# Earlier hand-overs between phases: Q/K loads inside the spill loop, expert blocks started before the second routing pass ends, and residual adds spread among the scatters

A Trainium2 kernel in raw Bass, reviewed for correctness before it was run.

## The reference

~~~python
import numpy as np
import jax
import jax.numpy as jnp
def _softmax(x, axis=-1):
    return jax.nn.softmax(x, axis=axis)
def _gelu(x):
    return jax.nn.gelu(x, approximate=True)
def _silu(x):
    return jax.nn.silu(x)
def _sigmoid(x):
    return jax.nn.sigmoid(x)
def _layernorm(x, axis=-1, eps=1e-05):
    m = jnp.mean(x, axis=axis, keepdims=True)
    v = jnp.var(x, axis=axis, keepdims=True)
    return (x - m) / jnp.sqrt(v + eps)
def _scatter_add(tgt, idx, src, axis=0):
    return tgt.at[idx].add(src)
def _segment_sum(src, seg, n):
    return jax.ops.segment_sum(src, seg, n)
kernel_name = 'mk_seq_preln_d1_jaxref_r8_15c86d'
def setup_inputs(seed: int=0):
    np.random.seed(seed)
    _w = jnp.asarray
    def _L0_attn_setup():
        import jax, jax.numpy as jnp
        import numpy as np
        DIM = 128
        DIM_INNER = 192
        BATCH = 4
        SEQ = 512
        def log_g(x):
            return jnp.where(x >= 0, jnp.log(jax.nn.relu(x) + 0.5), -jax.nn.softplus(-x))
        def associative_scan_log(log_coeffs, log_values):
            a_star = jnp.cumsum(log_coeffs, axis=1)
            log_h0_plus_b = jax.lax.cumlogsumexp(log_values - a_star, axis=1)
            return a_star + log_h0_plus_b
        def _reference_tuple_inner(x, W_hg, b_hg, W_out, b_out, h0):
            seq_len = x.shape[1]
            hg = jnp.einsum('bsd,ed->bse', x, W_hg) + b_hg
            hidden, gate = jnp.split(hg, 2, axis=-1)
            log_coeffs = -jax.nn.softplus(gate)
            log_z = -jax.nn.softplus(-gate)
            log_values = log_z + log_g(hidden)
            prev_log_hidden = jnp.broadcast_to(log_g(h0)[None, None, :], (x.shape[0], 1, h0.shape[0]))
            log_values = jnp.concatenate([prev_log_hidden, log_values], axis=1)
            log_coeffs = jnp.pad(log_coeffs, ((0, 0), (1, 0), (0, 0)))
            log_out = associative_scan_log(log_coeffs, log_values)
            out = jnp.exp(log_out[:, -seq_len:])
            next_hidden = out[:, -1:]
            next_log_hidden = log_out[:, -1:]
            y = jnp.einsum('bsd,ed->bse', out, W_out) + b_out
            return (y, next_hidden, next_log_hidden)
        key = jax.random.key(seed)
        ks = jax.random.split(key, 6)
        s_in = 1.0 / np.sqrt(DIM)
        s_out = 1.0 / np.sqrt(DIM_INNER)
        return {'x': jax.random.normal(ks[0], (BATCH, SEQ, DIM), jnp.float32), 'W_hg': jax.random.normal(ks[1], (2 * DIM_INNER, DIM), jnp.float32) * s_in, 'b_hg': jnp.zeros((2 * DIM_INNER,), jnp.float32), 'W_out': jax.random.normal(ks[2], (DIM, DIM_INNER), jnp.float32) * s_out, 'b_out': jnp.zeros((DIM,), jnp.float32), 'h0': jax.random.normal(ks[3], (DIM_INNER,), jnp.float32)}
    _L0_attn_in = _L0_attn_setup()
    def _L0_ffn_setup():
        import jax, jax.numpy as jnp
        import numpy as np
        B, S, D, H, E, F, K = (2, 128, 128, 16, 8, 512, 2)
        EPS = 1e-05
        def _layernorm(x, g, b):
            mu = jnp.mean(x, axis=-1, keepdims=True)
            var = jnp.mean(jnp.square(x - mu), axis=-1, keepdims=True)
            return (x - mu) * jax.lax.rsqrt(var + EPS) * g + b
        key = jax.random.key(seed)
        ks = jax.random.split(key, 12)
        w = lambda k, shape: jax.random.normal(k, shape, dtype=jnp.float32) * 0.02
        return {'x': jax.random.normal(ks[0], (B, S, D), dtype=jnp.float32), 'ln1_g': jnp.ones((D,), jnp.float32), 'ln1_b': jnp.zeros((D,), jnp.float32), 'ln2_g': jnp.ones((D,), jnp.float32), 'ln2_b': jnp.zeros((D,), jnp.float32), 'Wq': w(ks[1], (D, D)), 'Wk': w(ks[2], (D, D)), 'Wv': w(ks[3], (D, D)), 'Wo': w(ks[4], (D, D)), 'Wg': w(ks[5], (D, E)), 'W1': w(ks[6], (E, D, F)), 'b1': jnp.zeros((E, F), jnp.float32), 'W2': w(ks[7], (E, F, D)), 'b2': jnp.zeros((E, D), jnp.float32)}
    _L0_ffn_in = _L0_ffn_setup()
    _d = {'L0_attn_x': _L0_attn_in['x'], 'L0_attn_W_hg': _L0_attn_in['W_hg'], 'L0_attn_b_hg': _L0_attn_in['b_hg'], 'L0_attn_W_out': _L0_attn_in['W_out'], 'L0_attn_b_out': _L0_attn_in['b_out'], 'L0_attn_h0': _L0_attn_in['h0'], 'L0_ffn_ln1_g': _L0_ffn_in['ln1_g'], 'L0_ffn_ln1_b': _L0_ffn_in['ln1_b'], 'L0_ffn_ln2_g': _L0_ffn_in['ln2_g'], 'L0_ffn_ln2_b': _L0_ffn_in['ln2_b'], 'L0_ffn_Wq': _L0_ffn_in['Wq'], 'L0_ffn_Wk': _L0_ffn_in['Wk'], 'L0_ffn_Wv': _L0_ffn_in['Wv'], 'L0_ffn_Wo': _L0_ffn_in['Wo'], 'L0_ffn_Wg': _L0_ffn_in['Wg'], 'L0_ffn_W1': _L0_ffn_in['W1'], 'L0_ffn_b1': _L0_ffn_in['b1'], 'L0_ffn_W2': _L0_ffn_in['W2'], 'L0_ffn_b2': _L0_ffn_in['b2']}
    _x0 = _d['L0_attn_x']
    _d['L0_attn_x'] = jax.random.normal(jax.random.fold_in(jax.random.key(seed), 1), (32, 256, 128), dtype=_x0.dtype)
    del _x0
    return _d
def reference(L0_attn_x, L0_attn_W_hg, L0_attn_b_hg, L0_attn_W_out, L0_attn_b_out, L0_attn_h0, L0_ffn_ln1_g, L0_ffn_ln1_b, L0_ffn_ln2_g, L0_ffn_ln2_b, L0_ffn_Wq, L0_ffn_Wk, L0_ffn_Wv, L0_ffn_Wo, L0_ffn_Wg, L0_ffn_W1, L0_ffn_b1, L0_ffn_W2, L0_ffn_b2):
    def _L0_attn_ref(x, W_hg, b_hg, W_out, b_out, h0):
        import jax, jax.numpy as jnp
        import numpy as np
        DIM = 128
        DIM_INNER = 192
        BATCH = 4
        SEQ = 512
        def log_g(x):
            return jnp.where(x >= 0, jnp.log(jax.nn.relu(x) + 0.5), -jax.nn.softplus(-x))
        def associative_scan_log(log_coeffs, log_values):
            a_star = jnp.cumsum(log_coeffs, axis=1)
            log_h0_plus_b = jax.lax.cumlogsumexp(log_values - a_star, axis=1)
            return a_star + log_h0_plus_b
        def _reference_tuple_inner(x, W_hg, b_hg, W_out, b_out, h0):
            seq_len = x.shape[1]
            hg = jnp.einsum('bsd,ed->bse', x, W_hg) + b_hg
            hidden, gate = jnp.split(hg, 2, axis=-1)
            log_coeffs = -jax.nn.softplus(gate)
            log_z = -jax.nn.softplus(-gate)
            log_values = log_z + log_g(hidden)
            prev_log_hidden = jnp.broadcast_to(log_g(h0)[None, None, :], (x.shape[0], 1, h0.shape[0]))
            log_values = jnp.concatenate([prev_log_hidden, log_values], axis=1)
            log_coeffs = jnp.pad(log_coeffs, ((0, 0), (1, 0), (0, 0)))
            log_out = associative_scan_log(log_coeffs, log_values)
            out = jnp.exp(log_out[:, -seq_len:])
            next_hidden = out[:, -1:]
            next_log_hidden = log_out[:, -1:]
            y = jnp.einsum('bsd,ed->bse', out, W_out) + b_out
            return (y, next_hidden, next_log_hidden)
        return _reference_tuple_inner(x, W_hg, b_hg, W_out, b_out, h0)[0]
    def _L0_ffn_ref(x, ln1_g, ln1_b, ln2_g, ln2_b, Wq, Wk, Wv, Wo, Wg, W1, b1, W2, b2):
        import jax, jax.numpy as jnp
        import numpy as np
        B, S, D, H, E, F, K = (2, 128, 128, 16, 8, 512, 2)
        EPS = 1e-05
        def _layernorm(x, g, b):
            mu = jnp.mean(x, axis=-1, keepdims=True)
            var = jnp.mean(jnp.square(x - mu), axis=-1, keepdims=True)
            return (x - mu) * jax.lax.rsqrt(var + EPS) * g + b
        Bb, Ss, Dd = x.shape
        Dh = Dd // H
        h = _layernorm(x, ln1_g, ln1_b)
        q = (h @ Wq).reshape(Bb, Ss, H, Dh)
        k = (h @ Wk).reshape(Bb, Ss, H, Dh)
        v = (h @ Wv).reshape(Bb, Ss, H, Dh)
        scores = jnp.einsum('bqhd,bkhd->bhqk', q, k) / jnp.sqrt(jnp.float32(Dh))
        attn = jax.nn.softmax(scores, axis=-1)
        ctx = jnp.einsum('bhqk,bkhd->bqhd', attn, v).reshape(Bb, Ss, Dd)
        x = x + ctx @ Wo
        m = _layernorm(x, ln2_g, ln2_b)
        xt = m.reshape(-1, Dd)
        T = xt.shape[0]
        probs = jax.nn.softmax(xt @ Wg, axis=-1)
        wts, idx = jax.lax.top_k(probs, K)
        wts = wts / jnp.sum(wts, axis=-1, keepdims=True)
        h1 = jax.nn.gelu(jnp.einsum('td,edf->etf', xt, W1) + b1[:, None, :])
        ye = jnp.einsum('etf,efd->etd', h1, W2) + b2[:, None, :]
        sel = ye[idx, jnp.arange(T)[:, None], :]
        moe_out = jnp.sum(wts[..., None] * sel, axis=1).reshape(Bb, Ss, Dd)
        return x + moe_out
    x = L0_attn_x
    x = x + _L0_attn_ref(_layernorm(x, axis=-1), L0_attn_W_hg, L0_attn_b_hg, L0_attn_W_out, L0_attn_b_out, L0_attn_h0)
    x = x + _L0_ffn_ref(_layernorm(x, axis=-1), L0_ffn_ln1_g, L0_ffn_ln1_b, L0_ffn_ln2_g, L0_ffn_ln2_b, L0_ffn_Wq, L0_ffn_Wk, L0_ffn_Wv, L0_ffn_Wo, L0_ffn_Wg, L0_ffn_W1, L0_ffn_b1, L0_ffn_W2, L0_ffn_b2)
    return x
_drawn_inputs = setup_inputs
def setup_inputs(seed=0):
    import zlib
    import numpy as np
    out = dict(_drawn_inputs(seed))
    spreads = {'L0_attn_b_hg': (0.0, 0.1),
     'L0_attn_b_out': (0.0, 0.1),
     'L0_ffn_ln1_g': (1.0, 0.6),
     'L0_ffn_ln1_b': (0.0, 0.8),
     'L0_ffn_ln2_g': (1.0, 0.6),
     'L0_ffn_ln2_b': (0.0, 0.8),
     'L0_ffn_b1': (0.0, 0.8),
     'L0_ffn_b2': (0.0, 0.28)}
    factors = {'L0_attn_h0': 3.165,
     'L0_ffn_Wq': 8.0,
     'L0_ffn_Wk': 8.0,
     'L0_ffn_Wv': 3.4,
     'L0_ffn_Wo': 3.972,
     'L0_ffn_W1': 3.478,
     'L0_ffn_W2': 3.185}
    for name, (base, spread) in spreads.items():
        noise = np.random.default_rng([zlib.crc32(name.encode()), seed]).standard_normal(out[name].shape)
        drawn = base * np.exp(spread * noise) if base else spread * noise
        out[name] = jnp.asarray(drawn.astype(out[name].dtype))
    for name, factor in factors.items():
        out[name] = (out[name] * factor).astype(out[name].dtype)
    return out
~~~

## The kernel before

This version passed the check below.

Parts that the change does not touch are left out, as marked.

~~~python
from contextlib import ExitStack
import numpy as np
import concourse.bass as bass
from concourse import mybir
ALU = mybir.AluOpType
ACT = mybir.ActivationFunctionType
AX = mybir.AxisListType
F32 = mybir.dt.float32
F16 = mybir.dt.float16
I32 = mybir.dt.int32
U32 = mybir.dt.uint32
P = 128
D = 128
NB, SL = 32, 256
T = NB * SL
NT = T // P
NG = NT // 4
NO = NT // 8
DI = 192
HC = DI // 2
HK = 64
NCH = DI // HK
H, DH = 16, 8
NE, F = 8, 512
FC = F // P
BS = 256
SEQ0 = [0, NB // 2, NB]
TILE0 = [q * SL // P for q in SEQ0]
GRP0 = [q // 2 for q in SEQ0]
OCT0 = [q // 4 for q in SEQ0]
BLK0 = [0]
for q0, q1 in zip(SEQ0, SEQ0[1:]):
    BLK0.append(BLK0[-1] + -(-(2 * (q1 - q0) * SL // BS + NE - 1) // 4) * 4)
NBLK = BLK0[-1]
HN, HBLK = TILE0[1], BLK0[1]
EPS = 1e-5
MUL = 32.0
BIG = 3.0e38
C_ID = 0
C_TRI = C_ID + P
C_KEY = C_TRI + P
C_END = C_KEY + NE
def constants():
# ... lines 44 to 46 left out
    c[:, C_KEY:C_KEY + NE] = NE - np.arange(NE)
    blocks = np.arange(NBLK, dtype=np.float32)[None]
    edge = np.zeros((4, 4, 2, SL), np.float16)
    edge[:, :, 1, :] = MUL
    return c, edge.reshape(4, -1), blocks
def layer_kernel(nc, x, w_hg, b_hg, w_out, b_out, h0, g1, be1, g2, be2, wq, wk, wv, wo, wg, w1, b1,
                 w2, b2, const, const_sel, const_blk, out):
    x_tok = x.rearrange("b (m p) d -> p (b m) d", p=P)
    out_tok = out.rearrange("b (m p) d -> p (b m) d", p=P)
    xs = nc.dram_tensor("expert_in", (NBLK * BS, 2 * D), F16, kind="Internal").ap()
    ys = nc.dram_tensor("expert_out", (NBLK * BS, D), F32, kind="Internal").ap()
    hl_dram = nc.dram_tensor("qk_parts", (NB, P, 4, SL), F16, kind="Internal").ap()
    ctx = ExitStack()
    with ctx:
        def sb(name, shape, dt=F32):
            return ctx.enter_context(nc.sbuf_tensor(name, shape, dt))
        def sem(name):
            return ctx.enter_context(nc.semaphore(name))
        bank = [ctx.enter_context(nc.psum_tensor(f"bank{k}", [P, 512], F32)) for k in range(8)]
# ... lines 66 to 69 left out
        X = sb("X", [P, NT, D])
        HT = sb("HT", [P, T])
        HTS = HT[:, :].bitcast(F16).rearrange("p (c t) -> p c t", c=2)
        MH = HT[:, :].rearrange("p (n d) -> p n d", d=D)
        V32 = MH
        MHL = HT[:, :].bitcast(F16).rearrange("p (n d) -> p n d", d=2 * D)
        Z = sb("Z", [P, NT, D])
# ... lines 77 to 98 left out
        QK = [sb(f"QK{s}", [P, 4, 2, SL], F16) for s in range(4)]
        VA = [sb(f"VA{s}", [P, 16, 64]) for s in range(2)]
# ... lines 101 to 124 left out
        at[0] = 0
        hl = [view(2 * 4 * SL, F16).rearrange("p (b c t) -> p b c t", b=2, c=4) for _ in range(2)]
        htg = [view(2 * 512, F16).rearrange("p (c t) -> p c t", c=2) for _ in range(2)]
        at[0] = 0
        PT = [view(512) for _ in range(8)]
        CT = view(512).rearrange("p (a t) -> p a t", a=2)
# ... lines 131 to 133 left out
        CN = view(2 * D).rearrange("p (t d) -> p t d", t=2)
        CNT = view(SL)
# ... lines 136 to 140 left out
        MT = view(512)
        lgs = [view(HN * NE) for _ in range(2)]
        key, oh1, oh2, l2, cum = (view(HN * NE) for _ in range(5))
        by_token = [view(HN) for _ in range(9)]
        w_2, dif = by_token[5:7]
        tot, off, nblk, endb = (view(NE) for _ in range(4))
# ... lines 147 to 154 left out
        XT = [view(2 * BS, F16).rearrange("p (c t) -> p c t", c=2) for _ in range(4)]
        G32 = [view(FC * BS) for _ in range(2)]
        GH, GL = ([QK[s][:, 2 * k:2 * k + 2, :, :].rearrange("p a b t -> p (a b t)") for s in range(4)]
                  for k in range(2))
        YB = [view(2 * D).rearrange("p (h d) -> p h d", h=2) for _ in range(2)]
# ... lines 160 to 170 left out
        b2_ready = sem("b2_ready")
        x_in = [sem(f"x_in{k}") for k in range(NO)]
        dve_own = sem("dve_own")
        pool_own = sem("pool_own")
# ... lines 175 to 213 left out
        qkv_done = sem("qkv_done")
        hi_ready = sem("hi_ready")
        lo_ready = sem("lo_ready")
        v3_ready = sem("v3_ready")
        hl_out = [sem(f"hl_out{k}") for k in range(2)]
        qk_in = [sem(f"qk_in{k}") for k in range(4)]
        va_ready = sem("va_ready")
# ... lines 221 to 245 left out
        lg_read = sem("lg_read")
        cnt_read = sem("cnt_read")
        xh5a = sem("xh5a")
        xh5d = sem("xh5d")
# ... lines 250 to 252 left out
        base_ready = sem("base_ready")
        lg_done = sem("lg_done")
        tot_ready = sem("tot_ready")
        cnt_sum = sem("cnt_sum")
        dif_ready = sem("dif_ready")
        exp6 = sem("exp6")
        idx_ready = sem("idx_ready")
        tab_ready = sem("tab_ready")
        route_done = sem("route_done")
        scattered = [sem(f"scattered{k}") for k in range(2)]
# ... lines 263 to 281 left out
        NPAR = 24
        ROUTE0 = SEQ0[1] + 4
        LAST = NO - 1
# ... lines 285 to 289 left out
        LEAD = 26
# ... lines 291 to 296 left out
        def used(eng, sem_, n):
            if not isinstance(n, int) or n >= 1:
                eng.wait_ge(sem_, n)
        def blocks(eng, first, body, second_part=None):
            for b in range(first, 4):
                body(b, b % 4)
            cut = HBLK // 4 - 2
            for r0, r1 in ((1, cut), (cut, NBLK // 4 - 2)) if second_part else ((1, NBLK // 4 - 2),):
                if second_part and r0 == cut:
                    second_part()
                with eng.Fori(r0, r1) as r:
                    for q in range(4):
# ... lines 309 to 315 left out
        def _(sp):
# ... lines 317 to 338 left out
            load_x(6)
            load_x(7)
            for h in range(2):
                par(wout[64 * h:64 * h + 64, :, :], w_out.rearrange("(c r) d -> r c d", r=HK))
                per_channel(h, bhg, b_hg)
                per_channel(h, h0s[:, :].rearrange("p (a c) -> p a c", a=1), h0)
            for k, src in enumerate((g1, be1, g2, be2)):
                par(aff[:, k:k + 1], src)
            par(wos[:, :], wo)
            par(wgs[:, :], wg)
            more(blkn[:, :], const_blk)
            more(b1s[:, :], b1)
            for r in (0, 32):
                more(b2in[r:r + 1, :, :], b2.rearrange("(a e) d -> a e d", a=1))
            sp.wait_ge(x_in[NO - 1], 16)
            sp.wait_ge(zero_ready, 1)
            rows = NBLK * BS // P
            xz = xs.rearrange("(p r) d -> p (r d)", r=rows)
            for k in range(rows * D // 512):
                sp.dma_start(xz[:, 1024 * k:1024 * k + 1024], zero.bitcast(F16)).then_inc(rows_clear, 16)
            sp.wait_ge(qk_zero, 4)
            for s in range(4):
                sp.dma_start(QK[s][31::32, :, :, :].rearrange("j g c t -> j (g c t)"), const_sel).then_inc(edge_in, 16)
            for i in range(NG):
                sp.wait_ge(hi_ready, i + 1)
                sp.wait_ge(lo_ready, i + 1)
                sp.dma_start(hl_dram[2 * i:2 * i + 2].rearrange("b p c t -> p b (c t)"),
                             hl[i % 2].rearrange("p b c t -> p b (c t)")).then_inc(hl_out[i % 2], 16)
            def load_qk(n):
                k = n // 2
                sp.wait_ge(hl_out[k % 2], 16 * (k // 2 + 1))
                if n >= 4:
                    sp.wait_ge(st_done, 16 * (n - 4) + 16)
                else:
                    sp.wait_ge(edge_in, 64)
                for r, (q, k) in enumerate(((0, 2), (1, 2), (0, 3))):
                    sp.dma_start(QK[n % 4][r::4, :, :, :], hl_dram[n, :, q:k + 1:k - q, :]
                                 .rearrange("(m g) c t -> m g c t", g=4)).then_inc(qk_in[n % 4], 16)
            def load_max(n):
                sp.wait_ge(nmt_ready, n + 1)
                sp.dma_start(QK[n % 4][31::32, :, 0, :], nmt[n % 2])\
                  .then_inc(nmt_in[n % 4], 16)
            for n in range(3):
                load_qk(n)
            def load_weight(k):
                if k >= 2:
                    sp.wait_ge(wsplit, 2 * (k - 1))
                e = k % NE
                if k < NE:
                    sp.dma_start(wst[k % 2][:, :], w1[e]).then_inc(wst_in[k % 2], 16)
                else:
                    sp.dma_start(wst[k % 2][:, :].rearrange("p (c f) -> p c f", c=FC),
                                 w2[e].rearrange("(c f) d -> f c d", f=P)).then_inc(wst_in[k % 2], 16)
            load_max(0)
            for n in range(1, NB):
                if n + 2 < NB:
                    load_qk(n + 2)
                load_max(n)
                if n < 2 * NE:
                    load_weight(n - 1)
                if n == 2 * NE - 1:
                    load_weight(n)
            def store_block(b, s):
                sp.wait_ge(yb_ready, b + 1)
                sp.dma_start(ys[bass.ds(b * BS, BS), :].rearrange("(h p) d -> p h d", p=P), YB[s])\
                  .then_inc(yb_out[s], 16)
            def load_block(b, q):
                sp.dma_start_transpose(XT[q], xs[bass.ds(b * BS, BS), :]).then_inc(xt_in[q], 16)
            def blocks_io(b, q):
                if exists(b + 7):
                    sp.wait_ge(up_done, b + 4)
                    load_block(b + 7, (q + 3) % 4)
                store_block(b, q % 2)
            sp.wait_ge(tab_ready, 2)
            sp.wait_ge(scattered[0], 32 * HN)
            for b in range(7):
                if b >= 4:
                    sp.wait_ge(up_done, b - 3)
                load_block(b, b % 4)
            blocks(sp, 0, blocks_io, second_part=lambda: sp.wait_ge(scattered[1], 32 * (NT - HN)))
            for i in range(NG):
                sp.wait_ge(comb, i + 1)
                sp.dma_start(out_tok[:, 4 * i:4 * i + 4, :], ob[i % 2]).then_inc(o_out[i % 2], 16)
            for s in range(2):
                sp.wait_ge(o_out[s], 16 * NG // 2)
        @block.gpsimd
        def _(pool):
            nc.gpsimd.memset(mhalf[:, :, :], -0.5).then_inc(preset, 1)
            def power(j, ready, done, n):
                pool.wait_ge(ready, j + 1)
                nc.gpsimd.tensor_tensor(rr[j % 2][:, 0:n, :], vv[j % 2][:, 0:n, :], mhalf[:, 0:n, :], ALU.pow)\
                    .then_inc(done, 1)
            def scaled(dst, src, j, n, t):
                return nc.gpsimd.tensor_scalar(dst, src, rr[j % 2][:, n, t:t + 1], nmr[j % 2][:, n, t:t + 1],
                                               ALU.mult, ALU.add)
            def power1(j):
                if j >= 2:
# ... lines 436 to 459 left out
            power1(0)
            for j in range(NO):
                if j + 1 < NO:
                    power1(j + 1)
                normed1(j)
# ... lines 465 to 513 left out
            power3(0)
            for j in range(NO):
                normed3(2 * j)
                normed3(2 * j + 1)
                if j + 1 < NO:
                    power3(j + 1)
            def expand(b):
# ... lines 521 to 558 left out
            def moments5(j):
                T_, S_ = nc.gpsimd.tensor_tensor, nc.gpsimd.tensor_scalar
# ... lines 561 to 590 left out
            def lo5(j):
                pool.wait_ge(hi5_ready, j + 1)
                nc.gpsimd.tensor_tensor(octet(MHL, j)[:, :, D:2 * D], xh[j % 2][:, :, :], octet(MHL, j)[:, :, 0:D],
                                        ALU.subtract).then_inc(mh_ready, 1)
            def base(j):
                nc.gpsimd.tensor_tensor(octet(X, j), octet(X, j), octet(Z, j), ALU.add).then_inc(base_ready, 1)
            def scatter(n, k):
                pool.indirect_dma_start(xs, bass.IndirectOffsetOnAxis(idx[:, k, n:n + 1], 0),
                                        MHL[:, n, :], None).then_inc(scattered[n // HN], 16)
            def scatter_step(i):
                first = 16 * (ROUTE0 + 2) + 4
                return first + i * (16 * NB - 4 - first) // (2 * HN)
            sent = [0]
            def scatter_due(before):
                i = sent[0]
                if i < 2 * HN and scatter_step(i) < before:
                    if i == 0:
                        pool.wait_ge(mh_ready, OCT0[1])
                        pool.wait_ge(idx_ready, 1)
                    pool.wait_ge(st_done, scatter_step(i) + 1)
# ... lines 611 to 614 left out
            for b in range(2, NB + 1):
                if b < NB:
                    expand(b)
                if b - 2 < 2 * NE:
                    split_weight(b - 2)
                j, phase = divmod(b - 6, 4)
                due = 16 * b + 5
                if 0 <= j < LAST and phase == 0:
                    moments5(j)
                    scatter_due(due)
                    normed5(j, 0)
                    scatter_due(due)
                    normed5(j, 1)
                if 0 <= j < LAST and phase == 1:
                    hi5(j)
                    scatter_due(due)
                    lo5(j)
                if 0 <= j < OCT0[1] and phase == 2:
                    base(j)
                while scatter_due(due):
                    pass
            pool.wait_ge(norm_last, 1)
            nc.gpsimd.tensor_tensor(rr[1][:, 0, :], vv[1][:, 0, :], mhalf[:, 0, :], ALU.pow).then_inc(rs_last, 1)
            lo5(LAST)
            for j in range(OCT0[1], NO):
                base(j)
            pool.wait_ge(mh_ready, NO)
            pool.wait_ge(idx_ready, 2)
            for n in range(HN, NT):
                for k in range(2):
                    ahead = 2 * (n - HN) + k - 8
                    if ahead >= 0:
                        pool.wait_ge(down_done, ahead * (HBLK - 10) // (2 * (NT - HN) - 8) + 1)
                    scatter(n, k)
            pool.wait_ge(base_ready, NO)
            pool.wait_ge(scattered[0], 32 * HN)
            pool.wait_ge(scattered[1], 32 * (NT - HN))
            for part in range(2):
                for s in range(2):
                    pool.wait_ge(yb_out[s], 8 * BLK0[part + 1])
                for n in range(TILE0[part], TILE0[part + 1]):
                    done = gat_in[1 + (n - HN) // 4 if part else 0]
                    for k in range(2):
                        if part == 0:
                            pool.wait_ge(down_done, HBLK + (2 * n + k) * (HBLK - 2) // (2 * HN) + 1)
                        pool.indirect_dma_start(gat[k][:, n, :], None, ys[0:BS * BLK0[part + 1], :],
                                                bass.IndirectOffsetOnAxis(idx[:, k, n:n + 1], 0))\
                            .then_inc(done, 16)
        @block.scalar
        def _(act):
            def copy(dst, src):
                return nc.scalar.activation(dst, src, ACT.Copy)
            def normed1(j):
                act.wait_ge(nmr1, j + 1)
                if j >= 2:
                    act.wait_ge(tp1, j - 1)
                for t in range(4):
                    last = nc.scalar.activation(xh[j % 2][:, t, :], X[:, 8 * j + t, :], ACT.Identity,
# ... lines 673 to 680 left out
            for s in range(2, 4):
# ... lines 682 to 684 left out
                last.then_inc(qk_zero, 1)
            for j in range(NO):
                normed1(j)
                if j >= 1:
                    hi1(j - 1)
            hi1(NO - 1)
            act.wait_ge(b3_done, 1)
            copy(bqkv[:, :], bank[3][:, 0:3]).then_inc(b3_ready, 1)
            act.wait_ge(bias_ready, 1)
            nc.scalar.activation(h0g[:, :], h0s[:, :], ACT.Sigmoid).then_inc(h0_sig, 1)
            def gates(u):
                s, c, k = u % 3, u % NCH, u % 2
                H_, G_ = bank[2 * k][:, :], bank[2 * k + 1][:, :]
# ... lines 698 to 703 left out
                nc.scalar.activation(ag[s], G_, ACT.Sigmoid, bias=bh2[:, 1, c:c + 1], scale=-1.0).then_inc(sig_g, 1)
            for u in range(NCH * NO):
                gates(u)
            def zed(i):
# ... lines 708 to 719 left out
            def parts3(i):
                s = i % 2
                act.wait_ge(qkv_done, i + 1)
                if i >= 2:
                    act.wait_ge(hl_out[s], 16 * (i // 2))
                for c in range(2):
                    last = nc.scalar.activation(hl[s][:, :, 2 * c, :],
                                                bank[3 * s + c][:, :].rearrange("p (b t) -> p b t", b=2),
                                                ACT.Identity, bias=bqkv[:, c:c + 1])
                last.then_inc(hi_ready, 1)
                copy(V32[:, 4 * i:4 * i + 4, :], bank[3 * s + 2][:, :].rearrange("p (n d) -> p n d", d=D))\
                    .then_inc(v3_ready, 1)
            for i in range(NG + 1):
                if i < NG:
                    zed(i)
                    hi3(i)
# ... lines 736 to 744 left out
                act.wait_ge(nmt_done, n + 1)
                if n >= 2:
                    act.wait_ge(nmt_in[(n - 2) % 4], 16 * ((n - 2) // 4 + 1))
                nc.scalar.activation(nmt[n % 2], bank[7][0:H, 0:SL], ACT.Copy, scale=1.0 / MUL)\
                    .then_inc(nmt_ready, 1)
            def ctx_evac(b):
                act.wait_ge(pv_done, 4 * b + 4)
                if b:
                    act.wait_ge(ctt_done, b)
                copy(CT, bank[5][:, :].rearrange("p (a t) -> p a t", a=2)).then_inc(ct_ready, 1)
            def cnt_evac(b):
                act.wait_ge(cnt_done, b + 1)
                nc.scalar.activation(CNT, bank[6][:, 0:SL], ACT.Identity, bias=bqkv[:, 2:3]).then_inc(cnt_ready, 1)
            def mt_evac(k):
                act.wait_ge(tp5, k + 1)
                if k:
                    act.wait_ge(lg_done, k)
                nc.scalar.activation(MT, bank[6][:, :], ACT.Identity, bias=aff[:, 3:4], scale=aff[:, 2:3])\
                    .then_inc(mt_ready, 1)
            def exp_gate(part):
                act.wait_ge(dif_ready, part + 1)
                n = TILE0[part + 1] - TILE0[part]
                nc.scalar.activation(w_2[:, 0:n], dif[:, 0:n], ACT.Exp).then_inc(exp6, 1)
            max_evac(0)
            for b in range(NB + 1):
                for c in range(16):
                    if b < NB:
                        exp_step(16 * b + c)
                    if c == 0 and group_at(b - 7) is not None:
                        mt_evac(group_at(b - 7))
                    if c == 2 and b == ROUTE0 + 1:
                        exp_gate(0)
                    if b > 0 and c == 3:
                        ctx_evac(b - 1)
                    if b + 1 < NB and c == 8:
                        max_evac(b + 1)
                    if b > 0 and c == 10:
                        cnt_evac(b - 1)
            act.wait_ge(nmr5, 1)
            act.wait_ge(tp5, 2 * LAST - 2)
            act.wait_ge(mh_ready, LAST - 1)
            for t in range(4):
                last = nc.scalar.activation(xh[LAST % 2][:, t, :], Z[:, 8 * LAST + t, :], ACT.Identity,
                                            bias=nmr[1][:, 0, t:t + 1], scale=rr[1][:, 0, t:t + 1])
            last.then_inc(xh5a, 1)
            for g in range(2):
                act.wait_ge(tp5, 2 * LAST + g + 1)
                nc.scalar.activation(MT_last[g], bank[g][:, :], ACT.Identity, bias=aff[:, 3:4], scale=aff[:, 2:3])\
                    .then_inc(mt_ready, 1)
            act.wait_ge(xh5a, 1)
            act.wait_ge(xh5d, 1)
            copy(octet(MHL, LAST)[:, :, 0:D], xh[LAST % 2][:, :, :]).then_inc(hi5_ready, 1)
            exp_gate(1)
            act.wait_ge(tab_ready, 2)
            def gelu(b, s):
                e = act.value_load(blke[0:1, bass.ds(b, 1)], min_val=0, max_val=NE - 1)
                act.wait_ge(up_done, b + 1)
                used(act, gl_ready, b - 1)
                for c in range(FC):
                    last = nc.scalar.activation(G32[s][:, BS * c:BS * c + BS],
                                                bank[2 + 2 * s + c // 2][:, BS * (c % 2):BS * (c % 2) + BS],
                                                ACT.Gelu_apprx_tanh, bias=b1s[:, bass.ds(e * FC + c, 1)])
                last.then_inc(gelu_done, 1)
            def experts(b, q):
                if exists(b + 2):
                    gelu(b + 2, q % 2)
            blocks(act, -2, experts)
        @block.vector
        def _(dve):
            V = nc.vector
            count = [0]
            def own(ins):
                ins.then_inc(dve_own, 1)
                count[0] += 1
            def settled():
                dve.wait_ge(dve_own, count[0])
            def stats(j, buf):
                for t in range(8):
                    last = V.bn_stats(mom[:, t, :], buf[:, 8 * j + t, :])
                own(last)
                settled()
            def moments(j, done, second=False):
                s = j % 2
                V.tensor_tensor(ssum[:, :], mom[:, :, 1], mom[:, :, 4], ALU.add)
                V.tensor_tensor(sdif[:, :], mom[:, :, 1], mom[:, :, 4], ALU.subtract)
                own(V.tensor_tensor(sm2[:, :], mom[:, :, 2], mom[:, :, 5], ALU.add))
                settled()
                V.tensor_scalar(mean[s][:, :], ssum[:, :], 0.5, None, ALU.mult)
                own(V.scalar_tensor_tensor(sq[:, :], sdif[:, :], D / 4.0, sdif[:, :], ALU.mult, ALU.mult))
                settled()
# ... lines 835 to 858 left out
            moments1(1)
            for j in range(NO):
                offsets(j, rs1, nmr1)
                if j >= 2:
                    lo1(j - 2)
                if j + 2 < NO:
                    moments1(j + 2)
                if j == NO - 2:
                    dve.wait_ge(params_in, 16 * NPAR)
                    V.tensor_scalar(bh2[:, 0, :], bhg[:, 0, :], 0.5, None, ALU.add)
                    V.tensor_scalar(bh2[:, 1, :], bhg[:, 1, :], -1.0, None, ALU.mult).then_inc(bias_ready, 1)
            lo1(NO - 2)
            lo1(NO - 1)
            dve.wait_ge(h0_sig, 1)
            dve.wait_ge(bias_ready, 1)
# ... lines 874 to 900 left out
            values(0)
            for u in range(NCH * NO):
                product(u)
                if u + 1 < NCH * NO:
                    values(u + 1)
                scans(u)
                if u % NCH == 2 and u > NCH:
                    add_y(u // NCH - 1)
            add_y(NO - 1)
            def lo3(i):
                dve.wait_ge(ht_hi, i + 1)
                V.scalar_tensor_tensor(htg[i % 2][:, 1, :], htg[i % 2][:, 0, :], -1.0, bank[6 + i % 2][:, :],
                                       ALU.mult, ALU.add).then_inc(ht_lo, 1)
            def parts3(i):
                s = i % 2
                dve.wait_ge(hi_ready, i + 1)
                for c in range(2):
                    last = V.scalar_tensor_tensor(hl[s][:, :, 2 * c + 1, :],
                                                  bank[3 * s + c][:, :].rearrange("p (b t) -> p b t", b=2),
                                                  bqkv[:, c:c + 1], hl[s][:, :, 2 * c, :], ALU.add, ALU.subtract)
                last.then_inc(lo_ready, 1)
            def moments3(j):
                dve.wait_ge(x1_ready, 2 * j + 2)
                stats(j, X)
                moments(j, norm3, True)
            moments3(0)
            for j in range(NO):
                if j >= 2:
                    dve.wait_ge(z_pool, 2 * j - 2)
                offsets(j, rs3, nmr3, 2)
                if j >= 1:
                    lo3(2 * j - 1)
                if j + 1 < NO:
                    moments3(j + 1)
                if j >= 1:
                    parts3(2 * j - 2)
                lo3(2 * j)
                if j >= 1:
                    parts3(2 * j - 1)
            lo3(NG - 1)
            parts3(NG - 2)
            parts3(NG - 1)
            def max_chunk(u):
                n, g, j = u // 16, u // 4 % 4, u % 4
# ... lines 945 to 977 left out
            def read_logits(k):
                dve.wait_ge(lg_done, k + 1)
                part, g = divmod(k, 2 * OCT0[1])
                V.tensor_copy(lgs[part][:, 4 * NE * g:4 * NE * g + 4 * NE], bank[7][:, 288:288 + 4 * NE])\
                    .then_inc(lg_read, 1)
# ... lines 983 to 989 left out
            def route(part):
# ... lines 991 to 999 left out
                if not part:
                    dve.wait_ge(lg_read, 2 * OCT0[1])
                dve.wait_ge(ones_ready, 1)
                dve.wait_ge(more_in, 64)
# ... lines 1004 to 1027 left out
                dve.wait_ge(cnt_sum, part + 1)
                V.tensor_copy(cnts, sums).then_inc(cnt_read, 1)
                dve.wait_ge(cnt_read, part + 1)
                yield
                step(V.tensor_scalar(cntn[:, :], cnts[:, 0:NE], float(BS - 1), None, ALU.add))
# ... lines 1033 to 1061 left out
                yield
                V.tensor_scalar(blke[:, of_blocks], blkf[:, 0:nb], float(NE - 1), None, ALU.min).then_inc(tab_ready, 1)
                yield
                dve.wait_ge(exp6, part + 1)
# ... lines 1066 to 1069 left out
                V.tensor_tensor(wts[:, 1, of_tiles], w_2, wts[:, 0, of_tiles], ALU.mult).then_inc(route_done, 1)
                for done in (idx_ready, tab_ready, route_done):
                    dve.wait_ge(done, part + 1)
                yield
# ... lines 1074 to 1110 left out
            last.then_inc(xh5d, 1)
            dve.wait_ge(lg_done, 2 * NO)
            step(V.tensor_copy(lgs[1][:, NE * (HN - 8):NE * HN], bank[2][:, 0:8 * NE]))
            dve.wait_ge(lg_read, 2 * LAST)
            for _ in route(1):
# ... lines 1116 to 1122 left out
            def y_out(b, s):
                dve.wait_ge(down_done, b + 1)
                used(dve, yb_out[s], 8 * (b - s))
                V.tensor_reduce(YB[s], bank[6 + s][:, :].rearrange("p (h k d) -> p h d k", h=2, k=2), AX.X, ALU.add)                    .then_inc(yb_ready, 1)
            def experts(b, q):
                if exists(b - 1):
                    y_out(b - 1, (q + 1) % 2)
                if exists(b + 2):
                    split(b + 2, (q + 2) % 4)
            blocks(dve, -2, experts)
            y_out(NBLK - 1, 1)
            dve.wait_ge(base_ready, NO)
            for i in range(NG):
                if i < GRP0[1]:
                    dve.wait_ge(gat_in[0], 32 * HN)
                else:
                    dve.wait_ge(gat_in[1 + i - GRP0[1]], 32 * 4)
# ... lines 1140 to 1154 left out
        def _(pe):
# ... lines 1156 to 1161 left out
            pe.wait_ge(const_in, 16)
            for j in range(NO):
                pe.wait_ge(xh1a, j + 1)
                if j >= 2:
# ... lines 1166 to 1194 left out
            def y_step(j):
# ... lines 1196 to 1208 left out
                last.then_inc(y_done, 1)
            for u in range(NCH * NO):
                hidden_gate(u)
                if u % NCH == 1 and u > NCH:
                    y_step(u // NCH - 1)
            y_step(NO - 1)
            def tp3_step(i):
                pe.wait_ge(xh3, i + 1)
# ... lines 1217 to 1219 left out
            def qkv(i):
                s = i % 2
                pe.wait_ge(ht_lo, i + 1)
                if i >= 2:
                    pe.wait_ge(lo_ready, i - 1)
                    pe.wait_ge(v3_ready, i - 1)
                pairs = ((w3h, 0), (w3h, 1), (w3l, 0))
# ... lines 1227 to 1234 left out
            pe.wait_ge(w3_ready, 2)
            pe.wait_ge(x1_ready, NG)
            for i in range(NG + 1):
                if i < NG:
                    tp3_step(i)
                if i >= 1:
# ... lines 1241 to 1331 left out
            def logits(k, dst, mt):
                pe.wait_ge(mt_ready, k + 1)
                for t in range(4):
                    last = mm(dst[:, NE * t:NE * t + NE], mt[:, P * t:P * t + P], wgs[:, :])
                last.then_inc(lg_done, 1)
            def counts(part, dst):
                pe.wait_ge(tot_ready, part + 1)
                mm(dst[:, 0:NE], ones[:, 0:P], tot)
                mm(dst[:, NE:2 * NE], cst[:, C_TRI:C_TRI + P], tot).then_inc(cnt_sum, 1)
            pe.wait_ge(lo_ready, NG - 1)
            pe.wait_ge(v3_ready, NG - 1)
            for u in range(LEAD):
                scores(0, u, False, True)
                if u == 17:
                    max_t(0)
            pe.wait_ge(lo_ready, NG)
            pe.wait_ge(v3_ready, NG)
            for t in range(16 * NB + 16):
                b, c = t // 16, t % 16
# ... lines 1351 to 1366 left out
                    ctx_t(b - 1)
                if b + 1 < NB and c == 7:
                    if 2 <= b < 2 + NE:
                        pe.wait_ge(b1_added, b - 1)
                    if group_at(b - 7) is not None:
                        pe.wait_ge(lg_read, group_at(b - 7) + 1)
                    if b == ROUTE0 + 1:
                        pe.wait_ge(cnt_read, 1)
                    max_t(b + 1)
                if b > 0 and c == 9:
                    ctx_n(b - 1)
                if b > 0 and c == 12:
                    ctx_o(b - 1, b + 1 < NB)
                if c == 13 and group_at(b - 6) is not None:
                    tp5_group(group_at(b - 6))
            pe.wait_ge(x3_ready, NB)
            pe.wait_ge(xh5a, 1)
            transposes(bank[0], xh[LAST % 2], 0).then_inc(tp5, 1)
            pe.wait_ge(xh5d, 1)
            transposes(bank[1], xh[LAST % 2], 4).then_inc(tp5, 1)
            for g in range(2):
                logits(2 * LAST + g, bank[2][:, 4 * NE * g:4 * NE * g + 4 * NE], MT_last[g])
            counts(1, bank[4][:, 0:2 * NE])
            pe.wait_ge(tab_ready, 2)
            pe.wait_ge(wsplit, 4 * NE)
            pe.wait_ge(b2_ready, 1)
            def expert_of(b):
                return pe.value_load(blke[0:1, bass.ds(b, 1)], min_val=0, max_val=NE - 1)
            def up_part(w, e, c):
                return w[:, bass.ds(e, 1), P * c:P * c + P].rearrange("p a f -> p (a f)")
            def up(b, q, e):
                for c in range(FC):
                    dst = bank[2 + 2 * (q % 2) + c // 2][:, BS * (c % 2):BS * (c % 2) + BS]
                    mm(dst, up_part(w1h, e, c), XT[q][:, 0, :], stop=False)
                    yield
                    mm(dst, up_part(w1h, e, c), XT[q][:, 1, :], start=False, stop=False)
                    yield
                    last = mm(dst, up_part(w1l, e, c), XT[q][:, 0, :], start=False)
                    if c < FC - 1:
                        yield
                last.then_inc(up_done, 1)
                yield
            def down(b, q, e):
                for h in range(2):
                    dst = bank[6 + q % 2][:, 2 * P * h:2 * P * h + 2 * P]
                    for c in range(FC):
                        x = slice(BS * c + P * h, BS * c + P * h + P)
# ... lines 1414 to 1426 left out
            carried = [pe.alloc_register(f"expert{k}") for k in range(4)]
            def experts(b, q):
                looped = not isinstance(b, int)
                u, qu = b + 3, (q + 3) % 4
                base = q if looped else b
                if looped and q == 0:
                    known.clear()
                    known.update((k, pe.snap(carried[k], min_val=0, max_val=NE - 1)) for k in range(4))
                if not looped and b == NBLK - 8:
                    known.clear()
                for x, k in ((u, base + 3), (b, base)):
                    if exists(x) and k not in known:
                        known[k] = expert_of(x)
                ups, downs = [], []
                if exists(u):
                    pe.wait_ge(xt_in[qu], 4 * (u - qu) + 16)
                    used(pe, gelu_done, u - 1)
                    ups = up(u, qu, known[base + 3])
                if exists(b):
                    pe.wait_ge(gl_ready, b + 1)
                    used(pe, yb_ready, b - 1)
                    downs = down(b, q, known[base])
                for turn in range(12):
                    for _ in zip(range(1), ups):
                        pass
                    for _ in zip(range(1 + turn % 2), downs):
                        pass
                    if turn == 4 and exists(b + 4):
                        known[base + 4] = expert_of(b + 4)
                    if turn == 8 and (looped and q == 3 or not looped and b == 3):
                        for k in range(4):
                            pe.reg_mov(carried[k], known[4 + k])
            blocks(pe, -3, experts)
def kernel(**inputs):
    import concourse.bacc as bacc
    from concourse.bass_utils import run_bass_kernel_spmd
    a = {k: np.asarray(v) for k, v in inputs.items()}
    const, const_sel, const_blk = constants()
    arrays = {
        "x": a["L0_attn_x"],
        "w_hg": a["L0_attn_W_hg"].T,
        "b_hg": a["L0_attn_b_hg"].reshape(4, HC).T,
        "w_out": a["L0_attn_W_out"].T,
        "b_out": a["L0_attn_b_out"].reshape(1, D),
        "h0": a["L0_attn_h0"].reshape(2, HC).T,
        "g1": a["L0_ffn_ln1_g"].reshape(D, 1),
        "be1": a["L0_ffn_ln1_b"].reshape(D, 1),
        "g2": a["L0_ffn_ln2_g"].reshape(D, 1),
        "be2": a["L0_ffn_ln2_b"].reshape(D, 1),
        "wq": a["L0_ffn_Wq"],
        "wk": a["L0_ffn_Wk"],
        "wv": a["L0_ffn_Wv"],
        "wo": a["L0_ffn_Wo"],
        "wg": a["L0_ffn_Wg"],
        "w1": a["L0_ffn_W1"],
        "b1": a["L0_ffn_b1"].reshape(NE, FC, P).transpose(2, 0, 1).reshape(P, NE * FC),
# ... lines 1483 to 1490 left out
    args = [nc.dram_tensor(k, v.shape, mybir.dt.from_np(v.dtype), kind="ExternalInput").ap()
            for k, v in arrays.items()]
    args.append(nc.dram_tensor("out", (NB, SL, D), F32, kind="ExternalOutput").ap())
# ... lines 1494 to 1496 left out
~~~

## The change

The change removes idle time at two phase boundaries. The first three Q/K loads are issued while the later projections are still being spilled, and ScalarE gains an explicit wait for all spills before attention reuses that scratch memory. The expert phase starts on the first half's blocks as soon as the last logits and counts have left their banks, and the second half's block table is awaited only midway through the block loop. The last four residual adds on GpSimd move in between the scatters of the second half.

~~~diff
--- before.py
+++ after.py
@@ -358,13 +358,8 @@
                 sp.dma_start(xz[:, 1024 * k:1024 * k + 1024], zero.bitcast(F16)).then_inc(rows_clear, 16)
             sp.wait_ge(qk_zero, 4)
             for s in range(4):
                 sp.dma_start(QK[s][31::32, :, :, :].rearrange("j g c t -> j (g c t)"), const_sel).then_inc(edge_in, 16)
-            for i in range(NG):
-                sp.wait_ge(hi_ready, i + 1)
-                sp.wait_ge(lo_ready, i + 1)
-                sp.dma_start(hl_dram[2 * i:2 * i + 2].rearrange("b p c t -> p b (c t)"),
-                             hl[i % 2].rearrange("p b c t -> p b (c t)")).then_inc(hl_out[i % 2], 16)
             def load_qk(n):
                 k = n // 2
                 sp.wait_ge(hl_out[k % 2], 16 * (k // 2 + 1))
                 if n >= 4:
@@ -373,14 +368,19 @@
                     sp.wait_ge(edge_in, 64)
                 for r, (q, k) in enumerate(((0, 2), (1, 2), (0, 3))):
                     sp.dma_start(QK[n % 4][r::4, :, :, :], hl_dram[n, :, q:k + 1:k - q, :]
                                  .rearrange("(m g) c t -> m g c t", g=4)).then_inc(qk_in[n % 4], 16)
+            for i in range(NG):
+                sp.wait_ge(hi_ready, i + 1)
+                sp.wait_ge(lo_ready, i + 1)
+                sp.dma_start(hl_dram[2 * i:2 * i + 2].rearrange("b p c t -> p b (c t)"),
+                             hl[i % 2].rearrange("p b c t -> p b (c t)")).then_inc(hl_out[i % 2], 16)
+                if 3 <= i < 6:
+                    load_qk(i - 3)
             def load_max(n):
                 sp.wait_ge(nmt_ready, n + 1)
                 sp.dma_start(QK[n % 4][31::32, :, 0, :], nmt[n % 2])\
                   .then_inc(nmt_in[n % 4], 16)
-            for n in range(3):
-                load_qk(n)
             def load_weight(k):
                 if k >= 2:
                     sp.wait_ge(wsplit, 2 * (k - 1))
                 e = k % NE
@@ -408,9 +408,9 @@
                 if exists(b + 7):
                     sp.wait_ge(up_done, b + 4)
                     load_block(b + 7, (q + 3) % 4)
                 store_block(b, q % 2)
-            sp.wait_ge(tab_ready, 2)
+            sp.wait_ge(lg_done, 2 * NO)
             sp.wait_ge(scattered[0], 32 * HN)
             for b in range(7):
                 if b >= 4:
                     sp.wait_ge(up_done, b - 3)
@@ -635,18 +635,18 @@
                     pass
             pool.wait_ge(norm_last, 1)
             nc.gpsimd.tensor_tensor(rr[1][:, 0, :], vv[1][:, 0, :], mhalf[:, 0, :], ALU.pow).then_inc(rs_last, 1)
             lo5(LAST)
-            for j in range(OCT0[1], NO):
-                base(j)
             pool.wait_ge(mh_ready, NO)
             pool.wait_ge(idx_ready, 2)
             for n in range(HN, NT):
                 for k in range(2):
                     ahead = 2 * (n - HN) + k - 8
                     if ahead >= 0:
                         pool.wait_ge(down_done, ahead * (HBLK - 10) // (2 * (NT - HN) - 8) + 1)
                     scatter(n, k)
+                if (n - HN) % 4 == 3 and 8 <= n - HN < 24:
+                    base(OCT0[1] + (n - HN - 8) // 4)
             pool.wait_ge(base_ready, NO)
             pool.wait_ge(scattered[0], 32 * HN)
             pool.wait_ge(scattered[1], 32 * (NT - HN))
             for part in range(2):
@@ -764,8 +764,10 @@
             def exp_gate(part):
                 act.wait_ge(dif_ready, part + 1)
                 n = TILE0[part + 1] - TILE0[part]
                 nc.scalar.activation(w_2[:, 0:n], dif[:, 0:n], ACT.Exp).then_inc(exp6, 1)
+            for s in range(2):
+                act.wait_ge(hl_out[s], 16 * NG // 2)
             max_evac(0)
             for b in range(NB + 1):
                 for c in range(16):
                     if b < NB:
@@ -794,9 +796,9 @@
             act.wait_ge(xh5a, 1)
             act.wait_ge(xh5d, 1)
             copy(octet(MHL, LAST)[:, :, 0:D], xh[LAST % 2][:, :, :]).then_inc(hi5_ready, 1)
             exp_gate(1)
-            act.wait_ge(tab_ready, 2)
+            act.wait_ge(tab_ready, 1)
             def gelu(b, s):
                 e = act.value_load(blke[0:1, bass.ds(b, 1)], min_val=0, max_val=NE - 1)
                 act.wait_ge(up_done, b + 1)
                 used(act, gl_ready, b - 1)
@@ -807,9 +809,9 @@
                 last.then_inc(gelu_done, 1)
             def experts(b, q):
                 if exists(b + 2):
                     gelu(b + 2, q % 2)
-            blocks(act, -2, experts)
+            blocks(act, -2, experts, second_part=lambda: act.wait_ge(tab_ready, 2))
         @block.vector
         def _(dve):
             V = nc.vector
             count = [0]
@@ -1386,9 +1388,10 @@
             transposes(bank[1], xh[LAST % 2], 4).then_inc(tp5, 1)
             for g in range(2):
                 logits(2 * LAST + g, bank[2][:, 4 * NE * g:4 * NE * g + 4 * NE], MT_last[g])
             counts(1, bank[4][:, 0:2 * NE])
-            pe.wait_ge(tab_ready, 2)
+            pe.wait_ge(tab_ready, 1)
+            pe.wait_ge(cnt_read, 2)
             pe.wait_ge(wsplit, 4 * NE)
             pe.wait_ge(b2_ready, 1)
             def expert_of(b):
                 return pe.value_load(blke[0:1, bass.ds(b, 1)], min_val=0, max_val=NE - 1)
@@ -1455,9 +1458,9 @@
                         known[base + 4] = expert_of(b + 4)
                     if turn == 8 and (looped and q == 3 or not looped and b == 3):
                         for k in range(4):
                             pe.reg_mov(carried[k], known[4 + k])
-            blocks(pe, -3, experts)
+            blocks(pe, -3, experts, second_part=lambda: pe.wait_ge(tab_ready, 2))
 def kernel(**inputs):
     import concourse.bacc as bacc
     from concourse.bass_utils import run_bass_kernel_spmd
     a = {k: np.asarray(v) for k, v in inputs.items()}
~~~

## The check

The check is the build for the chip, then a run in the instruction-level simulator with its race detector on. The run must end, and the outputs must be finite and agree with the reference within bounds. The ways it can end:

A. it passes
B. a data race: two accesses to the same memory (SBUF, PSUM or DRAM) that nothing orders, a PSUM bank conflict among them
C. a semaphore race: a wait that different increments can meet, or an increment or clear that is not ordered with a wait and can change what the wait sees
D. deadlock or hang: instructions wait on each other for ever, whether the build finds the cycle, the simulator stops, or the run times out
E. NaN or inf turns up in an output or on the way
F. wrong values: finite, but they differ from the reference by more than the check allows
G. a read of memory that was never written or still holds another tile's data, or an access out of bounds
H. the build refuses the kernel: no space, an operand or instruction that the hardware rules do not allow, or a check of the builder such as low-precision accumulation
I. the chip stops the program with an error

## The review, before the run

**Spill and Q/K loads.** `load_qk(0..2)` now runs at i = 3, 4, 5.
- It waits for `hl_out[0]` ≥ 16 (n = 0, 1) or `hl_out[1]` ≥ 16 (n = 2). Spill 2 cannot be issued before spill 0 lands, because ScalarE's `parts3(2)` waits `hl_out[0]` ≥ 16 before `hi_ready` 3. Only spill 0 can meet that threshold, and spill 1 is serialised against spill 3 in the same way.
- `edge_in` ≥ 64 equals four DMAs of 16, all issued before the loop. The loads write rows r = 0..2 mod 4 and the edge row 31 is 3 mod 4, so they are disjoint.
- No wait in this loop depends on a later SP instruction.

**Scratch reuse, `hl` to `PT`.** Both start at offset 0. The two `hl` tiles take 2048 words, which is `PT[0..3]`.
- Before, the loads stood behind every spill in the queue. Now `qk_in` says nothing about spills 6 to 15.
- The new `act.wait_ge(hl_out[s], 16 * NG // 2)` is 128, and each semaphore receives 8 × 16 = 128. It precedes `max_evac(0)` and every `exp_step`. ScalarE has finished `parts3` by then, so there is no cycle.

**First score banks: least trusted.** `qk_in[0]` used to imply `lo_ready` 16. It no longer does.
- The 26 leading scores now stand only behind `lo_ready` and `v3_ready` ≥ NG-1, while `parts3(15)` may still read banks 3, 4 and 5. The Trainium skill's PSUM page makes such an overlap within one bank and quadrant an error.
- The body of `scores` is not shown. The split waits fit a maximum pass kept to banks 0..2, which group 14 has freed, with NG awaited before the main loop.
- `max_t(0)` uses bank 7. Its last reader `lo3(15)` is ordered through `ht_lo` and `qkv(15)`.

**XT loads.** SP now waits `lg_done` ≥ 16: sixteen `logits` calls, the last two after all attention matmuls.
- That covers PE reads of `PT` and `MT_last`.
- XT (1024 words), G32 (2048) and YB (512) total 3584. If the offset is reset to 0 they fit inside `PT`'s 4096 words, clear of the routing scratch laid out after it. The reset itself is not shown. If the offset simply continues, nothing aliases.
- The `scattered[0]` wait still covers the first half's rows.

**Expert banks.** `up` writes banks 2..5.
- DVE copies bank 2 in a settled `step` before `route(1)`, and reads bank 4 in the copy that raises `cnt_read` to 2. PE waits for exactly that.
- Banks 6 and 7 wait for `gl_ready`, and DVE reaches `split` only after `route(1)`.

**Block table.** NBLK = 80, HBLK = 40, `cut` = 8, so the new waits stand before b = 32.
- By then PE has read at most `expert_of(35)` and ScalarE at most block 33. Column 40 is first read after `tab_ready` 2.
- DVE's concurrent write goes to `of_blocks` of part 1, columns 40..79.
- The existing concurrent use of the two halves of `xs` and `ys` passed, so run-time addresses appear to be distinguished.
- `carried` holds 32..35 across the two PE loops, and `known` is cleared and snapped again at q = 0.

**ScalarE order.** `exp_gate(1)` still precedes the first gelu, so `route(1)` gets `exp6`. `b1s` was finished in the early attention steps.

**Residual adds.** n-HN = 11, 15, 19, 23 gives `base(4..7)`, so `base_ready` still reaches 8.
- They follow `lo5(LAST)`. Gathers and the combine still wait `base_ready` ≥ NO.
- The scatters need `down_done` of at most 55·30//56 + 1 = 30. Those blocks need neither `base_ready` nor `scattered[1]`, which SP awaits only at b = 32.

**Numerics, shapes, dtypes.** Unchanged.

Chances: A 82, B 10, C 1, D 2, E 1, F 1, G 1, H 1, I 1.
Forecast: A.

## The result

The version passed the check. It also gave the right result on a Trainium2 chip.

## An earlier try

An earlier version of this change failed with a data race:

~~~text
RaceCondition: Single-core race (core 0)
WRITE(arena) without proper synchronization with prior op READ(arena) that updates hl_out0 to 128, but this WRITE only waited on hl_out0 >= 112. The prior op is SDMA packets on HWDGE queue of SP (qSPDynamicHW) engines 0,1,2,3,4,5,6,7,8,9,10,11,12,13,14,15 (#112 on engine 0).
Prior Instruction I-204 :  SP DMACopy wait:S[lo_ready]>=15 out=[dt.float16@qk_parts_set+3670016:[[1024, 128], [131072, 2], [1, 1024]]] in=[dt.float16@arena_set:[[17280, 128], [1024, 2], [1, 1024]]] queue=qSPDynamicHW mode=Copy oob_is_err=True cce_op=AluOpType.bypass single_packet=False ant_dge_precooked=True  update:S[hl_out0]+=16
Current Instruction I-2815 : ACT Activation wait:S[st_done]>=1 out=[dt.float32@arena_set:[[8640, 128], [1, 512]]] in=[dt.float32@bank3_set:[[512, 128], [1, 512]], 0, 0.3535533905932738, 0] func=ActivationFunctionType.Exp  update:S[exp_done]++1
~~~

From that version to this one:

~~~diff
--- before.py
+++ after.py
@@ -759,18 +759,20 @@
                 act.wait_ge(tp5, k + 1)
                 if k:
                     act.wait_ge(lg_done, k)
                 nc.scalar.activation(MT, bank[6][:, :], ACT.Identity, bias=aff[:, 3:4], scale=aff[:, 2:3])\
                     .then_inc(mt_ready, 1)
             def exp_gate(part):
                 act.wait_ge(dif_ready, part + 1)
                 n = TILE0[part + 1] - TILE0[part]
                 nc.scalar.activation(w_2[:, 0:n], dif[:, 0:n], ACT.Exp).then_inc(exp6, 1)
+            for s in range(2):
+                act.wait_ge(hl_out[s], 16 * NG // 2)
             max_evac(0)
             for b in range(NB + 1):
                 for c in range(16):
                     if b < NB:
                         exp_step(16 * b + c)
                     if c == 0 and group_at(b - 7) is not None:
                         mt_evac(group_at(b - 7))
                     if c == 2 and b == ROUTE0 + 1:
                         exp_gate(0)
~~~

## Which parts matter

Each of these was run through the same check:

- the change without its part at lines 362 to 366 (from `for i in range(NG):`) of the kernel before: failed with a data race ("RaceCondition: Single-core race (core 0) / READ(qk_parts) without proper synchronization with prior op WRITE(qk_parts) that updates hl_out0 to 144, but this READ only waited on hl_out0 >= 112. Both are SDMA packets (numbered per (queue, engine) ring, over the whole run, in the order their producers registered them): prior is packets on HWDGE queue of SP (qSPDynamicHW) engines 0,1,2,3,4,5,6,7,8,9,10,11,12,13,14,15 (#105 on engine 0); current is packets on HWDGE queue of SP (qSPDynamicHW) engines 0,1,2,3,4,5,6,7,8,9,10,11,12,13,14,15 (#109 on engine 0): sa")
- the change without its part at lines 377 to 382 (from `def load_max(n):`) of the kernel before: deadlocked ("DeadlockException: Deadlock detected! / simulate(): machine quiescent with 16 timeline(s) still parked — deadlock: /   core 0 I-146: parked on SemWait { wait: SyncWait { sync_type: semaphore, id: 161, ant_name: Some("hl_out0"), wait_mode: sem_ge_imm, wait_value: Some(16), wait_reg: None }, receive_overhead_ns: 0 }")
- the change without its part at lines 1390 to 1459 (from `pe.wait_ge(tab_ready, 2)`) of the kernel before: passed the check

## Why

**Scratch reuse decides, and a run shows it.** `hl` and `PT` both start at offset 0 of the arena. The earlier try lacked `act.wait_ge(hl_out[s], 16 * NG // 2)` and raced there.

The prior op is the spill of i = 14. It waits `lo_ready>=15`, and its target offset 3670016 is 28 × 131072, so sequences 28 and 29. It is the eighth spill on `hl_out0`, which brings it to 128. ScalarE knew only 112, from its own `act.wait_ge(hl_out[s], 16 * (i // 2))` at i = 14. The racing write is the Exp that waits `st_done>=1`; it fills 512 words at offset 0, inside that spill's source.

Before the change, the first Q/K loads were issued after all sixteen spills. The Trainium skill's DMA page says that when a later descriptor of one engine's queue completes, earlier ones have finished reading, though not writing. That fits the old order being accepted: `qk_in` implied that the spills had read `hl`. Loads issued at i = 3 to 5 say nothing about spills 6 to 15. The new wait asks 128 of each semaphore, and each gets 8 × 16 = 128. No cycle arises: spill 15 needs `hi_ready` and `lo_ready` 16, the first from ScalarE's work ahead of that wait, the second from DVE's `parts3(15)`, which DVE issues ahead of its attention work.

**Spills and early loads.** `load_qk(0)` and `load_qk(1)` wait for 16 on `hl_out[0]`. Spill 2 cannot be issued earlier than that, because `parts3(2)` on ScalarE waits for the same 16 before `hi_ready` reaches 3. `hl_out[1]` follows the same pattern.

The two runs with half the move left out show that each spill must be issued once. With both loops, the second spill 0 raised `hl_out0` to 144 while a load had only 112. With neither loop, no instruction increments `hl_out0` and its wait for 16 parks for ever. Neither run tests the margin of the final order.

**First score banks.** The leading scores now start behind `pe.wait_ge(lo_ready, NG - 1)` and the matching `v3_ready`, while group 15 may still be read from banks 3 to 5. The full run passed with bank conflicts checked. The race message shows the first Exp reading bank 3, and PE waits for `lo_ready` NG before the main loop. That the leading scores keep to banks 0 to 2 is inferred; the body of `scores` is not printed.

**Expert banks.** The logits of the last octet lie in bank 2 and the second counts in bank 4, and `up` writes banks 2 to 5. `pe.wait_ge(cnt_read, 2)` follows DVE's reads of both. Without it, `up` of block 1 could overwrite bank 4 before DVE had copied the second counts (not run). Bank 2 is already ordered: `counts(1)` waits for `tot_ready` 2, which belongs to `route(1)`, and DVE copies bank 2 before it starts `route(1)`. The run without PE's part restored `tab_ready` 2, a later wait. It shows that PE's early start is not needed for correctness; it does not test `cnt_read`.

**Block table.** HBLK = 40 and NBLK = 80, so `cut` is 8 and `second_part` runs before b = 32. Until then PE reads at most column 35, ScalarE 33, and SP loads block 38 at most. All belong to the first half.

**Residual adds.** n - HN = 11, 15, 19 and 23 give `base(4)` to `base(7)`, so `base_ready` reaches 8. The scatters ask at most `down_done` 30, and block 29 needs neither `scattered[1]` nor `base_ready`.

**Not settled.** No run dropped the `cnt_read` wait while keeping PE's `tab_ready` 1, moved `second_part`, or reverted the SP `lg_done` wait alone. The arena layout past `PT` is not fully printed.

## On a chip

The version gave the right result on a Trainium2 chip, which agrees with the simulator's pass. One right result still shows no margin: the Trainium skill's PSUM page describes a bank collision as a matter of accesses overlapping in time, so a missing order can stay hidden in a run whose timing keeps them apart. Whether the earlier try would have gone wrong on a chip was not run.

## The review in hindsight

The forecast was right. The deciding step was "Now `qk_in` says nothing about spills 6 to 15", followed by counting the new wait: 128 asked, 8 × 16 given. The earlier try failed at exactly that overlap, with 112 known and 128 needed.

The sentence before it, "Before, the loads stood behind every spill in the queue", leaves out why queue position ever helped. It covers the spills' reads of `hl`, which is all this reuse needs.

The place named as least trusted, the leading score banks, held in the full run. The review marked its claim about banks 0 to 2 as a fit, not a proof. The expert-bank step correctly identified `cnt_read` 2 as covering both DVE reads. No other real flaw shows.

## What to carry to other kernels

When a DMA moves earlier in its queue, list what its completion used to imply about the DMAs that stood ahead of it; whoever relied on that needs an explicit wait. Compare the value the next writer has actually waited for with the last user's final increment: here 112 against 128, one spill short. When a broad wait is replaced by a narrower one, find each reader of the reused banks and buffers and name the semaphore that now covers it.
